# A change to a kernel

A Trainium2 kernel in Tile. Each change is traced through the code before it is run; then its result is given, and at the end why.

## The inputs

The reference program's inputs, by name, type and shape:

~~~text
x: float32 [4, 192, 128, 128]
L0_conv_w_qkv: float32 [768, 192, 1, 1]
L0_conv_w_dw: float32 [768, 1, 3, 3]
L0_conv_w_proj: float32 [192, 192, 1, 1]
L0_conv_w_fc1: float32 [12, 192, 1, 1]
L0_conv_b_fc1: float32 [12]
L0_conv_w_fc2: float32 [192, 12, 1, 1]
L0_conv_b_fc2: float32 [192]
L0_conv_temperature: float32 [8, 1, 1]
L1_conv_pos_w: float32 [192, 1, 3, 3]
L1_conv_pos_b: float32 [192]
L1_conv_qkv_w: float32 [576, 192]
L1_conv_proj_w: float32 [192, 192]
~~~

## The kernel

This version passes the check below. Parts that the changes do not touch are left out, as marked.

~~~python
from contextlib import ExitStack
import concourse.bass as bass
import concourse.tile as tile
from concourse import mybir
from concourse._compat import with_exitstack
F32 = mybir.dt.float32
BF16 = mybir.dt.bfloat16
AF = mybir.ActivationFunctionType
ALU = mybir.AluOpType
AX = mybir.AxisListType
B, C, H, W = 4, 192, 128, 128
HEADS0 = 8
# ... lines 13 to 15 left out
HALF = 96
G = 64
NG = 3
RB = 4
NB = H // RB
PX = RB * W
RING = 12
RING_V = 16
SPARE = 3
NT = 9
HD1 = 32
ROW = NG * 4 * NT
PARTED = (slice(0, 60), slice(64, 112))
QR = 28
STRIP = 32
ENGINES = "PE DVE POOL ACT SP DMA".split()
class Schedule:
    LATENCY = 0.2
    def __init__(self, change, change_rank):
        self.ops, self.pools = [], {}
        self.change, self.change_rank = change, change_rank
    def add(self, engine, rank, cost, run, after=(), shape=None, latency=LATENCY):
        op = dict(engine=engine, rank=rank, cost=cost, run=run, shape=shape, latency=latency, seq=len(self.ops))
        op.update(after=list(after), first=[], users=[], issued=[])
        self.ops.append(op)
        return op
    def hold(self, pool, bufs, first, last):
        self.pools.setdefault((pool, bufs), []).append((first, last))
    def order(self):
        import heapq
        for (_, bufs), held in self.pools.items():
            held.sort(key=lambda h: (h[0]["rank"], h[0]["seq"]))
            for i, (first, _) in enumerate(held):
                if i >= bufs:
                    first["after"] += held[i - bufs][1]
                if i and held[i - 1][0] is not first:
                    first["first"].append(held[i - 1][0])
        for op in self.ops:
            op["left"] = len(op["after"]) + len(op["first"])
            for o in op["after"]:
# ... lines 56 to 69 left out
        while events:
# ... lines 71 to 75 left out
            for engine, ops in ready.items():
# ... lines 77 to 88 left out
                for o in op["users"]:
                    release(o, end + op["latency"] * (o["engine"] != engine))
# ... lines 91 to 93 left out
def runs(n, dy, size, reflect):
    p, i = divmod(n, NB)
    out = []
    for o in range(RB):
        r = i * RB + o + dy
        if not 0 <= r < H:
            if not reflect:
                continue
            r = -r if r < 0 else 2 * (H - 1) - r
        at = (p * H + r) % size
        if out and out[-1][2] + out[-1][1] == o:
            nxt = out[-1][0] + out[-1][1]
            if nxt % size == at and nxt < size + SPARE:
                out[-1][1] += 1
                continue
        out.append([at, 1, o])
    return out
def reached(n, dy):
    p, i = divmod(n, NB)
    rows = [i * RB + o + dy for o in range(RB)]
    return {p * NB + (-r if r < 0 else 2 * (H - 1) - r if r >= H else r) // RB for r in rows if -4 < r < H + 3}
# ... lines 115 to 117 left out
    def tile(self, shape, dtype, tag, name):
        at = self.given * self.width % self.whole.shape[1]
        self.given += 1
        return self.whole[:, at : at + self.width]
SINGLE = tuple(tuple((r, 1) for r in range(4)) for _ in range(4))
PAIRED = (((0, 2), (2, 2)), ((0, 2), (2, 1), (3, 1)), ((0, 2), (2, 2)), ((0, 1), (1, 2), (3, 1)))
class Rows:
# ... lines 125 to 135 left out
        first, j = self.place(t)
# ... lines 137 to 146 left out
    def spread_taps(self, t, copy):
        band, few = self.bands[t % 3], self.few[t]
        for i in range(4):
            group = slice(i * STRIP, (i + 1) * STRIP)
            copy(band[group, :, :, :, 1 : STRIP - 1], few[:, :, :, :, 1 : STRIP - 1])
            for e, m in ((i, 0), ((i + 1) % 4, STRIP - 1)):
                copy(band[group, e, :, :, m : m + 1], few[:, e, :, :, m : m + 1])
    def first_taps(self):
        for t in range(3):
            self.load_taps(t)
        for t, copy in enumerate((self.nc.vector.tensor_copy, self.nc.scalar.copy, self.nc.gpsimd.tensor_copy)):
            self.spread_taps(t, copy)
    def load_rows(self, t, pieces):
        first, j = self.place(t)
# ... lines 161 to 165 left out
        for e, r, n in pieces:
            c0 = first + j + e * (CH0 // 4)
            to = (r + e) % 4 * STRIP
            self.nc.sync.dma_start(
                self.u[t][to : to + n * STRIP, e].rearrange("p c w -> p (c w)"),
# ... lines 171 to 181 left out
class Stage:
    def __init__(self, ctx, tc, prefix, sbuf, psum, pools={}, change=(0.13, 0.05)):
        self.nc, self.bufs = tc.nc, {**sbuf, **psum}
        self.schedule, self.tiles, self.written, self.readers = Schedule(*change), {}, {}, {}
        self.pools = dict(pools)
        for n, k in self.bufs.items():
            if n in pools:
                continue
            space = dict(space=bass.MemoryType.PSUM) if n in psum else {}
            self.pools[n] = ctx.enter_context(tc.tile_pool(name=prefix + n, bufs=k, **space))
    def hold(self, tag, first, *last):
        self.schedule.hold(tag, self.bufs[tag], first, list(last))
    def tile(self, tag, key, shape=(128, PX), dtype=F32):
        t = self.tiles[key] = self.pools[tag].tile(list(shape), dtype, tag=tag, name="_".join(map(str, key)))
        return t
    def fill(self, kind, m, n, size, op):
        op["after"] += self.readers.get((kind, m, n - size // RB), [])
        self.written[kind, m, n] = [op]
    def read(self, kind, m, n, dy, op):
        for b in reached(n, dy):
            if b // NB == n // NB:
                op["after"] += self.written[kind, m, b]
                self.readers.setdefault((kind, m, b), []).append(op)
    def repeat(self, ring, kind, m, n, size, rank=None):
        if n * RB % size:
            return
        run = lambda: self.nc.scalar.copy(ring[m][:, size : size + SPARE, :], ring[m][:, 0:SPARE, :])
        after = self.written[kind, m, n] + self.readers.get((kind, m, n - size // RB), [])
        rank = after[0]["rank"] + 0.01 if rank is None else rank
        self.written[kind, m, n].append(self.schedule.add("ACT", rank, 0.55, (run,), after))
    def run(self, tc):
        with tc.manual_schedule():
            for op in self.schedule.order():
                f, *args = op["run"]
                f(*args)
def rows3(t):
    return t.rearrange("p (r w) -> p r w", w=W)
SMALL = "same same_row fold fold_rows ones ident temp".split()
FULL, COLS, ROWS, QUADS, QUARTERS = "128x128", "128x64", "64x128", "128x32", "64x64"
HALVES = [slice(0, G), slice(G, 128)]
EXTRA = 2 * B * CH0 + B
SM = EXTRA + B * 2 * CH0
# ... lines 224 to 230 stand in the diff
    "shared_pair": (-10.5337, 0),
    "first_half0_0": (-11.0801, 0),
    "second_half0_0": (-9.1745, 0),
    "qkev0_0": (-12.2520, 0),
    "qkst0_0": (-12.2622, 0),
    "first_half1_0": (-10.6217, 0),
    "second_half1_0": (-11.4242, 0),
    "qkev1_0": (-12.1789, 0),
    "qkst1_0": (-5.5430, 0),
    "first_half2_0": (-10.7952, 0),
    "second_half2_0": (-8.3455, 0),
    "qkev2_0": (-12.1932, 0),
    "qkst2_0": (-19.1101, 0),
    "first_half_v_0": (-10.8873, 0),
# ... lines 245 to 271 left out
    "tap": (-12.1176, 0),
    "vst0": (-11.5571, 0),
    "centre1": (-9.3757, 0),
    "side": (-10.4725, 0.19535),
    "side_sum": (-11.0068, 0.00009),
    "vst1": (-12.1054, 0),
}
PLACES = {
    "loads": (0.5697, 0),
    "h_product0": (-0.8250, 0),
    "h_evict0": (0.7179, 0),
    "h_product1": (-0.2901, 0),
    "h_evict1": (4.5043, 0),
    "h_product2": (-0.7755, 0),
    "h_evict2": (-0.2139, 0),
    "centre": (5.7183, 0),
    "tap": (2.8884, 0.19030),
# ... lines 289 to 294 stand in the diff
    "side2": (1.6271, 0.00019),
    "side_rows2": (1.4785, 0),
    "side_sum1": (10.8296, 0),
    "side_sum2": (5.4172, 0),
    "kv0": (1.7866, 0.00185),
    "kvev0": (-0.0330, 0.01478),
    "kv1": (3.2540, 0.00019),
    "kvev1": (-2.0029, 0),
    "kv2": (2.4499, 0),
    "kvev2": (1.1258, 0),
    "query0": (2.8659, 0),
    "prod0": (2.9696, 0),
    "query1": (3.3887, 0),
    "prod1": (3.0988, 0),
# ... lines 309 to 314 left out
    "top": (6.6680, 0),
    "below": (5.0643, 0),
    "exponential": (10.6231, 0),
    "total": (-2.1855, 0),
    "divide": (3.8560, 0),
    "part0": (-5.1709, 0),
    "rest": (-2.3314, 0),
    "part1": (-0.0711, 0),
    "part2": (1.6351, 0),
    "turn": (4, 0),
# ... lines 325 to 336 left out
def channel_attention_then_dilated_attention(ctx: ExitStack, tc: tile.TileContext, d, out: bass.AP):
# ... lines 338 to 347 left out
        mix1.append(const.tile([128, C], F32, tag=f"mix1{b}", name=f"mix1{b}"))
        mix2.append(const.tile([128, C], F32, tag=f"mix2{b}", name=f"mix2{b}"))
    for p in range(B // 2):
        biases.append(const.tile([128, NG], F32, tag=f"bias{p}", name=f"bias{p}"))
    qk_dram = dram.tile([H, 2 * C, B, W], F32, tag="qk_dram", name="qk_dram")
    v_dram = dram.tile([B // 2, 128, H, 2, W], F32, tag="v_dram", name="v_dram")
    v2_dram = dram.tile([B, G, H, W], F32, tag="v2_dram", name="v2_dram")
    wts2, xv_p = (ctx.enter_context(tc.tile_pool(name=n, bufs=1)) for n in ("p2w", "p2xv"))
    lent = xv_p.tile([128, XV * PX], F32, tag="lent", name="lent")
    with ExitStack() as early:
        band_p, u_p, few_p = (
            early.enter_context(tc.tile_pool(name=n, bufs=k)) for n, k in (("pab", 1), ("pau", 2), ("pax", 2))
        )
        rows = Rows(nc, d["bands"], qk_dram, few_p, band_p, u_p, lent)
# ... lines 362 to 375 left out
        def load_mix(b):
            nc.sync.dma_start(mix2[b][0:G], d["wp2"])
# ... lines 378 to 387 left out
def project(tc, x, load, other_loads, ahead, dwv, sums, qk_dram, v_dram, v2_dram):
    nc = tc.nc
    with ExitStack() as ctx:
        wts = ctx.enter_context(tc.tile_pool(name="p1w", bufs=1))
        wx, wx2 = (load(wts, n) for n in ("wx", "wx2"))
        stage = Stage(ctx, tc, "p1", dict(xt=4, xs=2, us=6, v=3, v2=3, side=3, ring=1), dict(pu=6, pa=1), change=(0.2, 3.9276))
        rings = stage.pools["ring"]
        vboth = rings.tile([128, RING + SPARE, 2, W + 2], F32, tag="vboth", name="vboth")
        ring = [vboth[:, :, 0], vboth[:, :, 1]]
        ring.append(rings.tile([128, RING + SPARE, W + 2], F32, tag="ring2", name="ring2"))
        for r in ring:
            nc.gpsimd.memset(r[:, :, 0 : W + 2 : W + 1], 0.0)
        stored = plan_projection(nc, stage, x, wx, wx2, dwv, vboth, ring, sums, qk_dram, v_dram, v2_dram)
        for t in range(3):
            for e in range(4):
                for r, n in (SINGLE if t else PAIRED)[e]:
                    run = (ahead.load_rows, t, [(e, r, n)])
                    stage.schedule.add("SP", -99 + t, 0.6, run, stored)
        for i, run in enumerate(other_loads):
            stage.schedule.add("SP", 8 + i, 0.5, run)
        stage.run(tc)
def plan_projection(nc, stage, x, wx, wx2, dwv, vboth, ring, sums, qk_dram, v_dram, v2_dram):
    add, hold, tile_of, tiles = stage.schedule.add, stage.hold, stage.tile, stage.tiles
    mm = nc.tensor.matmul
    flat = lambda a: a.rearrange("c h w -> c (h w)")
    def place(n):
        p, i = divmod(n, NB)
        return 2 * p, slice(i * RB, (i + 1) * RB)
    def loads(n):
        im0, rows = place(n)
        t = tile_of("xt", ("xt", n), (128, 3, PX))
        nc.sync.dma_start(t[:, 0:2, :], x[im0 : im0 + 2, 0:128, rows, :].rearrange("b c h w -> c b (h w)"))
        for im in range(2):
            nc.sync.dma_start(t[HALVES[im], 2, :], flat(x[im0 + im, 128:C, rows, :]))
        if n % 2:
            other = tile_of("xs", ("xs", n))
            for im in range(2):
                nc.sync.dma_start(other[HALVES[1 - im]], flat(x[im0 + im, 128:C, rows, :]))
    def first_half(n, mt):
        for im in range(2):
            pu = tile_of("pu", ("pu", n, mt, im))
            mm(pu, wx[:, mt * 128 : (mt + 1) * 128], tiles["xt", n][:, im, :], start=True, stop=False)
    def second_half(n, mt):
        for im in range(2):
            w = wx2[HALVES[im], mt * 128 : (mt + 1) * 128]
            mm(tiles["pu", n, mt, im], w, tiles["xt", n][HALVES[im], 2, :], start=False, stop=True)
    def shared_pair(n):
        for e in range(2):
            to = tile_of("pu", ("pu", n + e, 3, 2))
            of = tiles["xs", n + 1] if e else tiles["xt", n][:, 2, :]
            for im in range(2):
                half = HALVES[(im + e) % 2]
                mm(to[HALVES[im]], wx2[half, 2 * C + 128 :], of[half], start=True, stop=False)
    def shared_tile(n):
        for im in range(2):
            to = tiles["pu", n, 3, 2][HALVES[im]]
            mm(to, wx[:, 2 * C + 128 :], tiles["xt", n][:, im, :], start=False, stop=True)
    def qk_evict(n, mt, im):
        us = tiles.get(("us", n, mt)) or tile_of("us", ("us", n, mt), (128, RB, 2, W))
        nc.scalar.copy(us[:, :, im, :], rows3(tiles.pop(("pu", n, mt, im))))
    def qk_store(n, mt):
        im0, rows = place(n)
        nc.sync.dma_start(
            qk_dram[rows, mt * 128 : (mt + 1) * 128, im0 : im0 + 2, :].rearrange("h c b w -> c h (b w)"),
            tiles.pop(("us", n, mt)).rearrange("p h b w -> p h (b w)"),
        )
    def v_evict(n, m):
        at = n * RB % RING
        nc.scalar.copy(ring[m][:, at : at + RB, 1 : W + 1], rows3(tiles.pop(("pu", n, 3, m))))
    by_row = lambda a: a.rearrange("p r b w -> p (r b) w")
    def centre(n, shared):
        at = n * RB % RING
        if shared:
            to, of = rows3(tile_of("v2", ("v", n, True))), ring[2][:, at : at + RB, 1 : W + 1]
        else:
            to, of = tile_of("pa", ("pa", n), (128, RB, 2, W)), vboth[:, at : at + RB, :, 1 : W + 1]
            to, of = by_row(to), by_row(of)
        nc.scalar.activation(to, of, AF.Copy, scale=dwv[:, 2 if shared else 0, 4:5])
    def tap(n, t, last):
        acc = tiles["pa", n]
        to = tile_of("v", ("v", n, False), (128, RB, 2, W)) if last else acc
        for at, length, o in runs(n, t // 3 - 1, RING, False):
            nc.vector.scalar_tensor_tensor(
                by_row(to[:, o : o + length]),
                by_row(vboth[:, at : at + length, :, t % 3 : t % 3 + W]),
                dwv[:, 0, t : t + 1],
                by_row(acc[:, o : o + length]),
                ALU.mult,
                ALU.add,
            )
    def side(n, t):
        to = tile_of("side", ("side", n, t))
        for at, length, o in runs(n, t // 3 - 1, RING, False):
            nc.scalar.activation(
# ... lines 482 to 484 left out
                scale=dwv[:, 2, t : t + 1],
            )
    def side_sum(n, t):
        v, z = rows3(tiles["v", n, True]), rows3(tiles.pop(("side", n, t)))
        reach = runs(n, t // 3 - 1, RING, False)
        rows = slice(reach[0][2], reach[-1][2] + reach[-1][1])
        nc.gpsimd.tensor_add(v[:, rows, :], v[:, rows, :], z[:, rows, :])
    def v_store(n, shared):
        im0, rows = place(n)
# ... lines 494 to 498 left out
        for im in range(2):
# ... lines 500 to 511 left out
    def at(name, n, k=0):
        first, step = PLACES1.get(name) or PLACES1[f"{name}_{n % 2}"]
        return n + first + step * k
    load_ops, pairs, stored = {}, {}, []
    def plan_products(n):
        if n % 2 == 0:
            for m in (n, n + 1):
                load_ops[m] = add("SP", at("loads", m), 0.5, (loads, m), latency=6.0)
            two = [load_ops[n], load_ops[n + 1]]
# ... lines 521 to 542 left out
        last = add("PE", at("shared1", n), 0.86, (shared_tile, n), [shared], COLS)
# ... lines 544 to 557 left out
        for im in range(2):
# ... lines 559 to 561 left out
        for im in range(2):
            w = wx2[HALVES[im], 2 * C : 2 * C + 128]
            mm(tiles["pu", n, 3, im], w, tiles["xt", n][HALVES[im], 2, :], start=False, stop=True)
    def plan_conv(n):
        prev = first = add("ACT", at("centre0", n), 1.1, (centre, n, False), latency=0.3)
        for j, t in enumerate(AROUND):
            prev = add("DVE", at("tap", n, j), 1.24, (tap, n, t, j == 7), [prev])
# ... lines 569 to 575 left out
        prev = first = add("ACT", at("centre1", n), 0.66, (centre, n, True))
        stage.read("u", 2, n, 0, first)
        for j, t in enumerate(AROUND):
            sd = add("ACT", at("side", n, j), 0.64, (side, n, t))
            stage.read("u", 2, n, t // 3 - 1, sd)
            prev = add("POOL", at("side_sum", n, j), 1.28, (side_sum, n, t), [sd, prev])
# ... lines 582 to 590 left out
def gate_bias(nc, st, ps_g, p, xsum, xcol, xrow, wl, wl2, dwl, fc1T, bfc1, fc2T, bfc2, wprojI, wprojT, bias):
# ... lines 592 to 594 left out
    sums = lambda name: ps_g.tile([128, SM], F32, tag="sm", name=name)
# ... lines 596 to 599 left out
    reach = small([128, 3, 3, 3], "reach")
# ... lines 601 to 610 left out
    for im in range(2):
        half = slice(im * G, (im + 1) * G)
        pl = sums(f"pl{p}_{im}")[:HALF, : 2 * NT].rearrange("p (m t) -> p m t", m=2)
        for m in range(2):
            cols = slice(m * HALF, (m + 1) * HALF)
# ... lines 616 to 637 left out
    for im in range(2):
        half = slice(im * G, (im + 1) * G)
        for to, cols in ((pb[:, im : im + 1], slice(0, 128)), (pb[half, 2:3], slice(128, C))):
# ... lines 641 to 643 left out
def channel_attention(tc, d, load, qk_dram, mix1, mix2, rows, gates):
    nc = tc.nc
    with ExitStack() as ctx:
# ... lines 647 to 652 left out
        def bank(name, shape):
            taken.append(name)
            of = ps_x if len(taken) % 7 == 0 and len(taken) > 14 else ps_c
            return of.tile(shape, F32, tag="pc", name=name)
# ... lines 657 to 664 left out
        def convolve(band, u, e, c, pc, dx):
            to, of = shifted(dx)
# ... lines 667 to 679 left out
        def squares(hd, which, stats):
            flat = stats.rearrange("p b c s -> p (b c) s")
# ... lines 682 to 704 left out
        def cut_convolved(hd, edges, us, taps):
            pcut = {edge: bank(f"pcut{hd}_{edge}", [128, B, W]) for edge in edges}
            for dx in (1, 0, 2):
                to, of = shifted(dx)
# ... lines 709 to 721 left out
        def cut_kept(edge, pcut, us):
            s_cut = us[edge][:, 0].rearrange("p (b w) -> p b w", w=W)
            nc.scalar.copy(s_cut, pcut[edge])
            return s_cut
        def cut_turned(hd, edge, s_cut):
# ... lines 727 to 730 left out
            of = turned.rearrange("p b (k h c) -> p (b k) h c", k=2, h=2)[:, :, :, :CH0]
            nc.scalar.copy(
                cut.rearrange("p b k (h c) -> p (b k) h c", h=2), of[:, :, ::-1, :] if edge % 2 else of
            )
            return cut
        def cut_squares(cut, sums, done):
# ... lines 737 to 739 left out
            for which, sq in enumerate(sums):
# ... lines 741 to 744 left out
        def products(hd, q, sq, k, sk, us, taps, done):
            gram = bank(f"gram{hd}", [128, B, W])[:, :, : 2 * CH0]
            cuts, two = [], 2 * CH0
            pcut = {}
            for b in range(B):
                for v in range(W // 4):
                    if (b, v) == (1, W // 8) and mixes:
                        mixes.pop()()
                    if (b, v) == (3, W // 8):
                        sums = ps_s.tile([128, SM], F32, tag="sm", name=f"sm{hd}")
                        extra = sums[:two, EXTRA:].rearrange("p (b c) -> p b c", b=B)
                        for im in range(B):
                            for edge, cut in enumerate(cuts):
# ... lines 758 to 760 left out
                    for e in range(2):
                        pair = lambda a: a[:, b, 2 * v + e].rearrange("p c w -> p (c w)")
                        nc.tensor.matmul(
                            gram[e * G : e * G + two, b, :], pair(q), pair(k), start=v == 0, stop=v == W // 4 - 1
# ... lines 765 to 772 left out
            own = st.tile([two, B, CH0], F32, tag="own", name=f"own{hd}")
            other = st.tile([two, B, CH0], F32, tag="other", name=f"other{hd}")
            for r, to in enumerate((own, other)):
                pick_row = small["same_row"][:, r : r + 1].unsqueeze(1).to_broadcast([two, B, CH0])
                mine = extra.rearrange("p b (h r c) -> p b h r c", h=2, r=2)[:, :, :, r, :]
                by_half = lambda a: a.rearrange("p b (h c) -> p b h c", h=2)
                nc.vector.tensor_mul(by_half(to), mine, by_half(pick_row))
            nc.vector.tensor_add(own, own, other)
            kept = st.tile([128, B, CH0, 2], F32, tag="kept", name=f"kept{hd}")
            for e in range(2):
                rows = slice(e * G, e * G + two)
                nc.vector.tensor_mul(
                    kept[rows],
                    gram[rows].rearrange("p b (c w) -> p b c w", w=2),
                    small["same"][rows].unsqueeze(1).unsqueeze(1).to_broadcast([two, B, CH0, 2]),
                )
                nc.vector.reduce_sum(part[rows], kept[rows].rearrange("p b c w -> p (b c) w"), axis=AX.X)
            sm = sums[:CH0]
            nc.tensor.matmul(
                sm[:, B * CH0 : 2 * B * CH0], small["ones"][:, :CH0], sk.rearrange("p b c -> p (b c)"), start=True, stop=True
            )
            for b in range(B):
                nc.tensor.matmul(
                    sm[:, 2 * B * CH0 + b : 2 * B * CH0 + b + 1], sq[:, b, :], small["ones"][:, :1], start=True, stop=True
                )
            nc.tensor.matmul(sm[:, : B * CH0], small["fold"], part, start=True, stop=False)
            nc.tensor.matmul(
                sm[:, : B * CH0], small["fold_rows"], own.rearrange("p b c -> p (b c)"), start=False, stop=True
            )
            by_image = lambda a: a.rearrange("p (b c) -> p b c", b=B)
            nc.vector.tensor_copy(logits[:, :, hd % 2, :CH0], by_image(sm[:, : B * CH0]))
            nc.vector.tensor_copy(nk[:, :, hd % 2, :], by_image(sm[:, B * CH0 : 2 * B * CH0]))
            nc.vector.tensor_copy(nq[:, :, hd % 2], sm[:, 2 * B * CH0 : EXTRA])
        def finish(hd):
# ... lines 807 to 817 left out
            top, tot = (fin.tile([CH0, B], F32, tag=t, name=f"{t}{hd}") for t in ("top", "tot"))
            nc.vector.tensor_reduce(top, rows, AX.X, ALU.max)
            nc.vector.tensor_sub(rows, rows, wide(top))
# ... lines 821 to 826 left out
        def mix(hd):
            low = min(max(128 - hd * CH0, 0), CH0)
            pm = ps_s.tile([128, SM], F32, tag="sm", name=f"pm{hd}")[:, :C]
            for b in range(B):
                mine = slice(b * STRIP, (b + 1) * STRIP)
# ... lines 832 to 834 left out
            for b in range(B):
# ... lines 836 to 838 left out
                if low < CH0:
                    at = G + hd * CH0 + low - 128
                    nc.gpsimd.dma_start(mix2[b][at : at + CH0 - low], mixed[first + low : first + CH0])
        opening, pending, mixes = [gate(ps_s) for gate in gates], [], []
        def step(works):
            while works:
                try:
                    return next(works[0])
                except StopIteration:
                    works.pop(0)
# ... lines 849 to 851 left out
        def head(hd):
            fulls, stats = [], []
            for which, pool in enumerate((q_p, k_p)):
                fulls.append(pool.tile([128, B, W // 2, CH0, 2], F32, tag="conv", name=f"conv{which}_{hd}"))
                stats.append(st.tile([128, B, CH0, 6], F32, tag=f"stats{which}", name=f"stats{which}_{hd}"))
            order = sorted((0.75 * n + k, n, dx) for n in range(2 * CH0) for k, dx in enumerate((1, 0, 2)))
            pcs, sums = {}, []
            for _, n, dx in order:
                which, j, e = n // CH0, n % CH0 // 4, n % 4
                if dx == 1:
                    pcs[n] = bank(f"pc{hd}_{n}", [128, B, W])
# ... lines 863 to 866 left out
                evicted(fulls[which], stats[which], e * (CH0 // 4) + j, pcs.pop(n))
# ... lines 868 to 885 left out
        with tc.manual_schedule(engines={mybir.EngineType.PE, mybir.EngineType.SP, mybir.EngineType.Pool}):
# ... lines 887 to 890 left out
            while pending:
                step(pending)
            for left in mixes:
                left()
def second_pass(tc, x, w2, xv_p, mix1, mix2, biases, v_dram, v2_dram, out):
    nc = tc.nc
    with ExitStack() as ctx:
        pool = lambda name, bufs, **kw: ctx.enter_context(
            tc.tile_pool(name=name, bufs=bufs, **kw)
        )
        stage = Stage(
            ctx,
            tc,
            "p2",
# ... lines 905 to 911 stand in the diff
        add, hold, tile_of, tiles = stage.schedule.add, stage.hold, stage.tile, stage.tiles
        fill, read, repeat, written = stage.fill, stage.read, stage.repeat, stage.written
        rings = pool("p2r", 1)
        wp1, wq1, wq2, wkv, wkv2, wo, wo2, posw, posb, pick, order, spread, unit = (w2[n] for n in SECOND)
        nc.vector.tensor_scalar_add(posw[:, :, 4], posw[:, :, 4], 1.0)
        def ring_of(name, rows, width):
            return rings.tile([128, rows + SPARE, width], F32, tag=name, name=name)
        hboth = rings.tile([128, RING + SPARE, 2, W + 2], F32, tag="hboth", name="hboth")
        hring = [hboth[:, :, 0], hboth[:, :, 1], ring_of("hring2", RING, W + 2)]
        kring = [ring_of(f"kring{g}", RING, W + 2 * g + 2) for g in range(NG)]
        vring = [ring_of(f"vring{g}", RING_V, W + 2 * g + 2) for g in range(NG)]
        for r in hring:
            nc.gpsimd.memset(r[:, :, 0 : W + 2 : W + 1], 0.0)
        def at(name, n, k=0):
            first, step = PLACES[name]
            return n + first + step * k
        mm = nc.tensor.matmul
        def loads(n, j, im):
            p, i = divmod(n, NB)
            rows = slice(i * RB, (i + 1) * RB)
            flat = lambda a: a.rearrange("c h w -> c (h w)")
            t = tile_of("xv", ("xv", n, j, im))
            if j < 2:
                of = v_dram[p, :, rows, im, :] if j else x[2 * p + im, 0:128, rows, :]
                nc.sync.dma_start(rows3(t), of)
                return
            for e, of in enumerate((x[2 * p + im, 128:C], v2_dram[2 * p + im])):
                nc.sync.dma_start(t[HALVES[e]], flat(of[:, rows, :]))
        def h_product(n, m, j):
            p = n // NB
            ps = tile_of("pc", ("ph", n, m)) if j == 0 else tiles["ph", n, m]
            for im in range(2):
# ... lines 944 to 946 left out
                to, cols = (ps, slice(0, 128)) if m < 2 else (ps[HALVES[im]], slice(128, C))
                mm(to, w[:, cols], tiles["xv", n, j, im], start=j == 0, stop=j == 2)
        def h_evict(n, m):
            at = n * RB % RING
            nc.scalar.activation(
                hring[m][:, at : at + RB, 1 : W + 1],
                rows3(tiles.pop(("ph", n, m))),
                AF.Identity,
                bias=biases[n // NB][:, m : m + 1],
            )
        def plan_h(n):
            loaded = [
                [add("SP", at("loads", n, j), 0.1, (loads, n, j, im), latency=6.0) for im in range(2)]
# ... lines 960 to 962 left out
            for m in range(3):
                us, shape = (0.86, FULL) if m < 2 else (0.96, COLS)
                ops = [add("PE", at(f"h_product{m}", n, j), us, (h_product, n, m, j), shape=shape) for j in range(3)]
                for j, op in enumerate(ops):
                    op["after"] += ops[j - 1 : j] if j else []
                    for im in range(2):
                        if m in (im, 2):
                            op["after"].append(loaded[j][im])
                            used[j][im].append(op)
                ev = add("ACT", at(f"h_evict{m}", n), 0.62, (h_evict, n, m), [ops[2]])
                fill("h", m, n, RING, ev)
                repeat(hring, "h", m, n, RING)
                hold("pc", ops[0], ev)
            for j in range(3):
# ... lines 977 to 998 stand in the diff
        def moved(n, k, t):
# ... lines 1000 to 1015 stand in the diff
            for at, length, o in runs(n, ty - 1, RING, False):
                nc.scalar.activation(
                    rows3(to[:, tx, :])[:, o : o + length, :],
                    hring[2][:, at : at + length, tx : tx + W],
                    AF.Identity if (ty, tx) == (1, 1) else AF.Copy,
                    bias=posb[:, 2:3] if (ty, tx) == (1, 1) else 0.0,
                    scale=posw[:, 2, 3 * ty + tx : 3 * ty + tx + 1],
                )
        def side_rows(n, ty):
            reach = runs(n, ty - 1, RING, False)
            px = slice(reach[0][2] * W, (reach[-1][2] + reach[-1][1]) * W)
            nc.gpsimd.dma_start(
                tiles["side", n, 1][:, :, px], tiles.pop(("side", n, ty))[:, :, px], accum_op=ALU.add
            )
        def side_sum(n, tx):
            three = tiles["side", n, 1]
            if tx == 1:
                y = tile_of("y2", ("y", n, 2))
                nc.gpsimd.tensor_add(y, three[:, 0, :], three[:, 1, :])
                return
            y = tiles["y", n, 2]
            nc.gpsimd.tensor_add(y, y, tiles.pop(("side", n, 1))[:, 2, :])
        def summed_by_transfer(rank, us, run, after):
            issue = add("POOL", rank, 0.7, run, after)
# ... lines 1040 to 1060 stand in the diff
                for tx in range(3):
                    sd = add("ACT", at(f"side{ty}", n, tx), 0.72, (side, n, ty, tx), firsts.get(ty, [])[-1:])
                    read("h", 2, n, ty - 1, sd)
                    firsts.setdefault(ty, []).append(sd)
                if j:
                    after = [firsts[1][-1], firsts[ty][-1], *sums[-1:]]
                    sums.append(summed_by_transfer(at(f"side_rows{ty}", n), 5.8, (side_rows, n, ty), after))
                    hold("side", firsts[ty][0], sums[-1])
            for tx in (1, 2):
                sums.append(add("POOL", at(f"side_sum{tx}", n), 1.26, (side_sum, n, tx), sums[-1:]))
            hold("middle", firsts[1][0], sums[-1])
            return [sums[-2], two, both, [both, sums[-1]]]
        def kv_product(n, pair, j):
            w = wkv[:, pair, :]
            for im in range(2):
                key = ("pkv", n, pair, im)
                if j == 0:
                    mm(rows3(tile_of("pc", key)), w, tiles["y", n, im], start=True, stop=False)
# ... lines 1079 to 1081 left out
        def ring_rows(n, kind, g):
            ring, size = (kring, RING) if kind == "k" else (vring, RING_V)
            at = n * RB % size
            return ring, size, ring[g][:, at : at + RB, :], g + 1
        def kv_evict(n, pair, im, e, kind, g):
            _, _, rows, pad = ring_rows(n, kind, g)
            nc.scalar.copy(rows[HALVES[im], :, pad : pad + W], rows3(tiles["pkv", n, pair, im])[HALVES[e]])
        def reflect(n, kind, g):
            _, _, rows, pad = ring_rows(n, kind, g)
            nc.scalar.copy(rows[:, :, 0:pad], rows[:, :, 2 * pad : pad : -1])
            nc.scalar.copy(rows[:, :, pad + W :], rows[:, :, pad + W - 2 : W - 2 : -1])
        PAIRS = ((("k", 0), ("k", 1)), (("v", 0), ("v", 1)), (("k", 2), ("v", 2)))
        def plan_kv(n, y):
            used = []
            for pair in (0, 1, 2):
                a = add("PE", at(f"kv{pair}", n), 1.72, (kv_product, n, pair, 0), [y[2]], FULL)
                b = add("PE", at(f"kv{pair}", n, 1), 0.86, (kv_product, n, pair, 1), [a] + y[3], ROWS)
# ... lines 1099 to 1101 left out
                for im in range(2):
                    for e, (kind, g) in enumerate(groups):
# ... lines 1104 to 1106 left out
                    hold("pc", a, *(ops[-1] for ops in evs))
                for e, (kind, g) in enumerate(groups):
# ... lines 1109 to 1112 left out
                    bd = add("ACT", u, 0.45, (reflect, n, kind, g), evs[e] + evs[e][0]["after"])
# ... lines 1114 to 1116 left out
        def windows(ring, size, n, g, t):
            dil = g + 1
            dy, dx = (t // 3 - 1) * dil, (t % 3) * dil
            for at, length, o in runs(n, dy, size, True):
                yield ring[g][:, at : at + length, dx : dx + W], slice(o * W, (o + length) * W)
        def query(n, g, j):
            q = tile_of("q", ("q", n, g)) if j == 0 else tiles["q", n, g]
# ... lines 1124 to 1127 left out
            for im in range(2):
                mm(rows3(q[HALVES[im]]), wq1[:, g * G : (g + 1) * G], tiles["y", n, im], start=True, stop=False)
        def prod(n, g, ty):
            to = tile_of("prod", ("prod", n, g, ty), (128, 3, PX))
            for win, px in windows(kring, RING, n, g, 3 * ty):
                three = bass.AP(tensor=win.tensor, offset=win.offset, ap=[win.ap[0], [g + 1, 3], *win.ap[1:]])
                q = rows3(tiles["q", n, g][:, px])
                nc.vector.tensor_mul(
                    to[:, :, px].rearrange("p t (r w) -> p t r w", w=W),
# ... lines 1137 to 1139 left out
        def pick_sums(n, row):
            sc = tile_of("sc", ("sc", n)) if row == 0 else tiles["sc", n]
            for k in range(4 * row, min(4 * row + 4, NG * NT)):
                quad = k % 4
                mm(
                    sc[quad * 32 : (quad + 1) * 32, :],
# ... lines 1146 to 1150 left out
        def plan_scores(n, y):
            prods, used, picks = [], [], []
            for g in range(NG):
                a = add("PE", at(f"query{g}", n), 1.0, (query, n, g, 0), [y[2]], COLS)
                b = add("PE", at(f"query{g}", n, 1), 0.45, (query, n, g, 1), [a] + y[3], QUARTERS)
                used += [a, b]
                mine = []
                for ty in range(3):
                    op = add("DVE", at(f"prod{g}", n, ty), 1.67, (prod, n, g, ty), [b])
                    read("k", g, n, (ty - 1) * (g + 1), op)
                    mine.append(op)
                hold("q", a, *mine)
                prods += mine
            for row in range(7):
                of = prods[4 * row // 3 : min(4 * row + 3, NG * NT - 1) // 3 + 1]
                op = add("PE", at(f"pick{row % 2 * (row < 6)}", n, row // 2), 0.86, (pick_sums, n, row), of, QUADS)
                op["after"] += picks[-1:]
                picks.append(op)
            for k, op in enumerate(prods):
                hold("prod", op, picks[(3 * k + 2) // 4])
            return used, picks
        nh = RB * NG
        taps = lambda a: a.rearrange("p (q t) -> p q t", t=NT)
        wide = lambda a: a.unsqueeze(2).to_broadcast([128, 4 * nh, NT])
        parts = [rings.tile([128, nh, NT, 3, 4], BF16, tag=f"parts{k}", name=f"parts{k}") for k in range(1)]
# ... lines 1176 to 1183 stand in the diff
            s_sb = tiles.pop(("s_sb", n))
            st = tiles["st", n] = tile_of("sc", ("st", n))[:, : 4 * nh * NT]
            for r in range(RB):
                mm(st[:, r * ROW : (r + 1) * ROW], s_sb[:, r * W : (r + 1) * W], order, start=True, stop=True)
        def top(n):
            nc.vector.tensor_reduce(tile_of("mx", ("mx", n), (128, 4 * nh)), taps(tiles["st", n]), AX.X, ALU.max)
        def below(n):
            nc.vector.tensor_sub(taps(es[n % len(es)]), taps(tiles.pop(("st", n))), wide(tiles.pop(("mx", n))))
        def exponential(n):
            e = taps(es[n % len(es)])
            nc.scalar.activation(e, e, AF.Exp, scale=HD1**-0.5)
        def total(n):
            sm = tile_of("sm", ("sm", n), (128, 4 * nh))
            nc.vector.reduce_sum(sm, taps(es[n % len(es)]), axis=AX.X)
            nc.vector.reciprocal(sm, sm)
        def divide(n):
            e = taps(es[n % len(es)])
            nc.gpsimd.tensor_mul(e, e, wide(tiles.pop(("sm", n))))
        def part0(n):
            nc.scalar.copy(part(n, 0), whole(n))
        def rest(n):
            nc.gpsimd.tensor_sub(whole(n), whole(n), part(n, 0))
        def part1(n):
            nc.scalar.copy(part(n, 1), whole(n))
# ... lines 1208 to 1222 stand in the diff
                op = add(engine, at(run.__name__, n), us, (run, n), chain[-1:], shape)
                chain.append(op)
                return op
            s = then("ACT", 0.58, evicted_scores)
# ... lines 1227 to 1250 stand in the diff
            ex = tile_of("ex", ("ex", n, g, ty), (128, 3, PX))
            e_sb = tiles["e_sb", n].rearrange("p (r g) w -> p r g w", g=NG)[:, :, g, :]
            for t in range(3 * ty, 3 * ty + 3):
                half = PARTED[t % 2]
                mm(rows3(ex[:, t % 3, :]), spread[half, t, :], e_sb[half], start=True, stop=True)
        def term(n, g, ty):
            ex = tiles.pop(("ex", n, g, ty))
            to = tile_of("term" if ty else "first", ("term", n, g, ty), (128, 3, PX))
            for win, px in windows(vring, RING_V, n, g, 3 * ty):
                three = bass.AP(tensor=win.tensor, offset=win.offset, ap=[win.ap[0], [g + 1, 3], *win.ap[1:]])
                by_row3 = lambda a: a[:, :, px].rearrange("p t (r w) -> p t r w", w=W)
                nc.vector.tensor_mul(by_row3(to), by_row3(ex), three)
        def term_sum(n, g, k):
            add_to = nc.gpsimd.tensor_add
            first = tiles["term", n, g, 0]
            if k < 2:
                add_to(first, first, tiles.pop(("term", n, g, k + 1)))
            elif k == 2:
                add_to(tile_of("acc", ("acc", n, g)), first[:, 0, :], first[:, 1, :])
            else:
                acc = tiles["acc", n, g]
                add_to(acc, acc, tiles.pop(("term", n, g, 0))[:, 2, :])
        def out_product(n, m, g):
            if g == 0:
                for e in range(2 - m):
                    tile_of("pc", ("po", n, m, e))
            acc = tiles["acc", n, g]
            if m:
                for half in HALVES:
                    mm(tiles["po", n, 1, 0][half], wo2[half, g, :], acc[half], start=g == 0, stop=g == NG - 1)
                return
            for im in range(2):
                half = HALVES[im]
                mm(tiles["po", n, 0, im], wo[half, g, :], acc[half], start=g == 0, stop=g == NG - 1)
        def out_evict(n, m, e):
            nc.scalar.copy(tile_of("o", ("o", n, m, e)), tiles.pop(("po", n, m, e)))
        def store(n, m, e):
            p, i = divmod(n, NB)
            rows = slice(i * RB, (i + 1) * RB)
            o = tiles.pop(("o", n, m, e))
# ... lines 1291 to 1295 left out
        def plan_mixed(n, w):
            sums, spreads = [], []
            for g in range(NG):
                terms, prev = [], []
                for ty in range(3):
                    k = 3 * g + ty
                    ex = add("PE", at("expand", n, k), 0.48, (expand, n, g, ty), w, ROWS)
                    tm = add("DVE", at("term", n, k), 1.67, (term, n, g, ty), [ex])
                    read("v", g, n, (ty - 1) * (g + 1), tm)
                    hold("ex", ex, tm)
                    spreads.append(ex)
                    terms.append(tm)
                    if ty:
                        prev = [add("POOL", at("term_sum", n, 4 * g + ty - 1), 3.5, (term_sum, n, g, ty - 1), [tm, *(prev or terms[:1])])]
                        hold("term", tm, prev[0])
                for i in (2, 3):
                    prev.append(add("POOL", at("term_sum", n, 4 * g + i), 1.3, (term_sum, n, g, i), prev[-1:]))
                hold("first", terms[0], prev[-1])
                sums.append((prev[-2], prev[-1]))
            hold("e_sb", w[0], *spreads)
            used = []
            for m in range(2):
                ops = []
                for g in range(NG):
                    after = [sums[g][1]] + ops[-1:]
                    u = at(f"out{m}", n, g)
                    us, shape = (0.45, QUARTERS) if m else (0.87, ROWS)
                    ops.append(add("PE", u, us, (out_product, n, m, g), after, shape))
                used += ops
                for e in range(2 - m):
                    ev = add("ACT", at(f"outev{m}", n, e), 0.58, (out_evict, n, m, e), ops[-1:])
                    hold("pc", ops[0], ev)
                    st = add("SP", at(f"store{m}", n, e), 0.3, (store, n, m, e), [ev], latency=5.0)
                    hold("o", ev, st)
            for g in range(NG):
                hold("acc", sums[g][0], *[op for op in used if op])
        ys, reads = {}, {}
        for n in range(2 * NB + 2):
# ... lines 1334 to 1339 left out
            if n >= 2:
                b = n - 2
                used, picks = plan_scores(b, ys[b])
                first, _, _, _ = ys.pop(b)
                hold("y", begun.pop(b), *(reads[b] + used))
                hold("y2", first, *(reads.pop(b) + used))
                plan_mixed(b, plan_softmax(b, picks))
        stage.run(tc)
def _shapes_only():
# ... lines 1349 to 1351 left out
    fold = np.zeros((2, G, CH0), f)
# ... lines 1353 to 1357 left out
    for t in range(NT):
        for h in range(4):
# ... lines 1360 to 1362 left out
            for part in range(3):
                spread[t % 2 * G + t // 2 * 12 + part * 4 + h, t, h] = 1
    import ml_dtypes
    bf = ml_dtypes.bfloat16
    return {
        "same": np.tile(np.eye(2, dtype=f), (G, 1)),
# ... lines 1369 to 1379 left out
def _laid_out(inputs):
# ... lines 1381 to 1388 left out
    def twice(w):
        g = w.reshape(NG, G, -1).transpose(1, 0, 2)
# ... lines 1391 to 1393 left out
    def rest(w):
        return np.concatenate([w[128:], w[128:]])
    def by_tile(w):
        return np.stack([w[:128], w[:128], rest(w)], axis=1)
# ... lines 1398 to 1409 left out
    out = {
        "x": a["x"],
        "wx": wx[:128],
        "wx2": rest(wx),
        "bands": bands,
        "cuttaps": np.pad(
            cuttaps.reshape(2, 2 * CH0, HEADS0, 2, 3, CH0), ((0, 0), (0, G - 2 * CH0), (0, 0), (0, 0), (0, 0), (0, STRIP - CH0))
        ).reshape(128, HEADS0, 2, 3, STRIP),
        "wl": wq[3 * C :].T[:128],
        "wl2": rest(wq[3 * C :].T),
# ... lines 1420 to 1430 left out
        "posw": by_tile(a["L1_conv_pos_w"].reshape(C, NT)),
        "posb": by_tile(a["L1_conv_pos_b"].reshape(C, 1))[:, :, 0],
# ... lines 1433 to 1458 left out
~~~

## The check

Each version is built for the chip and then run in the instruction-level simulator with its race detector on. The run must end, and the outputs must be finite and agree with the reference within bounds. A version can fail by a data race, a semaphore race, a deadlock, NaN or inf, wrong values, a read of memory that it has not written, or a refusal by the build. The simulator fills memory that was never written with NaN and refuses most reads of bytes that still belong to an earlier tile. Tile gives a tile its slot at its first write; tiles of one tag take their slots in the order in which the code first writes them, while other ready work may be reordered; a deadlock over slots is found when the kernel is built.

## Change 1, to the kernel above

~~~diff
--- before.py
+++ after.py
@@ -224,7 +224,7 @@
 XV = 8
 GATE = "wl wl2 dwl fc1T bfc1 fc2T bfc2 eye wprojT".split()
 SECOND = "wp1 wq1 wq2 wkv wkv2 wo wo2 posw posb pick order spread unit".split()
-SUMMED, MOVED, TAPS = (0, 1, 2, 6, 7, 5), (3, 8), 0.075
+SUMMED, MOVED, TAP = (0, 1, 2, 7, 5), (3, 8, 6), 0.65
 AROUND = (0, 1, 2, 6, 7, 8, 3, 5)
 PLACES1 = {
     "loads": (-10.5941, 0),
@@ -289,6 +289,7 @@
     "moved": (-0.0827, 0),
     "moved_sum0": (3.1492, 0),
     "moved_sum1": (4.7398, 0),
+    "moved_sum2": (4.7398, 0),
     "side1": (1.2593, 0.00003),
     "side0": (0.7171, 0.00011),
     "side_rows0": (2.1868, 0),
@@ -905,7 +906,7 @@
             dict(
                 xv=XV, y=3, y2=3, prod=3, middle=2, side=1, moved=1, first=2, term=2, acc=4, o=2, s_sb=1, mx=2, sm=2, e_sb=2,
             ),
-            dict(pc=2, ex=1, q=1, tp=1, sc=1),
+            dict(pc=2, ex=1, q=1, pa=1, sc=1),
             dict(xv=xv_p),
             (0.12, 1.6704),
         )
@@ -977,22 +978,27 @@
                 for im in range(2):
                     hold("xv", loaded[j][im], *used[j][im])
         by_row = lambda a: a.rearrange("p r b w -> p (r b) w")
-        def centre(n):
+        def centre(n, im):
             at = n * RB % RING
-            to, of = tile_of("y", ("y", n), (128, RB, 2, W)), hboth[:, at : at + RB, :, 1 : W + 1]
-            for im in range(2):
-                tiles["y", n, im] = to[:, :, im, :]
             nc.scalar.activation(
-                by_row(to), by_row(of), AF.Identity, bias=posb[:, 0:1], scale=posw[:, 0, 4:5]
+                rows3(tile_of("pa", ("pa", n, im))),
+                hboth[:, at : at + RB, im, 1 : W + 1],
+                AF.Identity,
+                bias=posb[:, 0:1],
+                scale=posw[:, 0, 4:5],
             )
-        def tap(n, t):
-            to = acc = tiles["y", n]
+        def tap(n, im, t, last):
+            acc = to = rows3(tiles["pa", n, im])
+            if last:
+                if not im:
+                    tile_of("y", ("y", n), (128, RB, 2, W))
+                to = tiles["y", n, im] = tiles["y", n][:, :, im, :]
             for at, length, o in runs(n, t // 3 - 1, RING, False):
                 nc.vector.scalar_tensor_tensor(
-                    by_row(to[:, o : o + length]),
-                    by_row(hboth[:, at : at + length, :, t % 3 : t % 3 + W]),
+                    to[:, o : o + length],
+                    hboth[:, at : at + length, im, t % 3 : t % 3 + W],
                     posw[:, 0, t : t + 1],
-                    by_row(acc[:, o : o + length]),
+                    acc[:, o : o + length],
                     ALU.mult,
                     ALU.add,
                 )
@@ -1000,16 +1006,16 @@
             to = tile_of("moved", ("moved", n), (128, 2, RB, 2, W)) if k == 0 else tiles["moved", n]
             for at, length, o in runs(n, t // 3 - 1, RING, False):
                 nc.scalar.activation(
-                    by_row(to[:, k, o : o + length]),
+                    by_row(to[:, min(k, 1), o : o + length]),
                     by_row(hboth[:, at : at + length, :, t % 3 : t % 3 + W]),
                     AF.Copy,
                     scale=posw[:, 0, t : t + 1],
                 )
         def moved_sum(n, k):
-            reach = runs(n, MOVED[1 - k] // 3 - 1, RING, False)
+            reach = runs(n, MOVED[k] // 3 - 1, RING, False)
             flat = lambda a: a[:, reach[0][2] : reach[-1][2] + reach[-1][1]].rearrange("p r b w -> p (r b w)")
             of = tiles["moved", n]
-            nc.gpsimd.dma_start(flat(tiles["y", n] if k else of[:, 0]), flat(of[:, 1 - k]), accum_op=ALU.add)
+            nc.gpsimd.dma_start(flat(of[:, 0] if k else tiles["y", n]), flat(of[:, 1 if k else 0]), accum_op=ALU.add)
         def side(n, ty, tx):
             key = ("side", n, ty)
             to = tile_of("middle" if ty == 1 else "side", key, (128, 3, PX)) if tx == 0 else tiles[key]
@@ -1040,21 +1046,25 @@
             return add("DMA", rank + 0.01, us, (lambda: None,), [issue], latency=2.0)
         begun = {}
         def plan_conv(n):
-            prev = first = add("ACT", at("centre", n), 1.25, (centre, n), latency=0.3)
-            for m in range(2):
-                read("h", m, n, 0, first)
-            for j, t in enumerate(SUMMED):
-                prev = add("DVE", at("tap", n, j), 1.19, (tap, n, t), [prev])
-                for m in range(2):
-                    read("h", m, n, t // 3 - 1, prev)
-            begun[n] = first
-            two, mvs = prev, []
+            last = []
+            for im in range(2):
+                prev = first = add("ACT", at("centre", n, im), 0.65, (centre, n, im), last[-1:], latency=0.3)
+                read("h", im, n, 0, first)
+                for j, t in enumerate(SUMMED):
+                    prev = add("DVE", at("tap", n, len(SUMMED) * im + j), TAP, (tap, n, im, t, j == len(SUMMED) - 1), [prev])
+                    read("h", im, n, t // 3 - 1, prev)
+                hold("pa", first, prev)
+                last.append(prev)
+            begun[n] = last[0]
+            two, mvs, both = prev, [], []
             for k, t in enumerate(MOVED):
-                mvs.append(add("ACT", at("moved", n, k), 1.15, (moved, n, k, t), mvs[-1:]))
+                mvs.append(add("ACT", at("moved", n, k), 1.15, (moved, n, k, t), (both if k == 2 else mvs)[-1:]))
                 for m in range(2):
                     read("h", m, n, t // 3 - 1, mvs[k])
-            both = summed_by_transfer(at("moved_sum0", n), 4.0, (moved_sum, n, 0), mvs)
-            both = summed_by_transfer(at("moved_sum1", n), 4.0, (moved_sum, n, 1), [both, two])
+                if k:
+                    after = [mvs[k], mvs[0], *both]
+                    both = [summed_by_transfer(at(f"moved_sum{k - 1}", n), 4.0, (moved_sum, n, k), after)]
+            both = summed_by_transfer(at("moved_sum2", n), 4.0, (moved_sum, n, 0), [*both, two])
             hold("moved", mvs[0], both)
             firsts, sums = {}, []
             for j, ty in enumerate((1, 0, 2)):
@@ -1176,8 +1186,6 @@
         es = [rings.tile([128, nh * 4 * NT], F32, tag=f"e{k}", name=f"e{k}") for k in range(1)]
         part = lambda n, s: parts[n % len(parts)][:, :, :, s, :]
         whole = lambda n: es[n % len(es)].rearrange("p (q f t) -> p q t f", f=4, t=NT)
-        across = stage.pools["tp"].tile([128, 4, W], F32, tag="tp", name="across")
-        nc.vector.memset(across, 0.0)
         def evicted_scores(n):
             nc.scalar.copy(tile_of("s_sb", ("s_sb", n)), tiles.pop(("sc", n)))
         def by_pixel(n):
@@ -1208,15 +1216,16 @@
         def part2(n):
             nc.gpsimd.tensor_sub(part(n, 2), whole(n), part(n, 1))
         def turn(n, i):
+            across = tile_of("q", ("across", n, i), (128, 4, W))
             for k in range(4):
                 of = parts[n % len(parts)][:, 4 * i + k].rearrange("p t s f -> p (t s f)")
-                for rows, cols in zip(PARTED, (slice(0, 60), slice(60, 108))):
+                for rows, cols in zip((slice(0, G), PARTED[1]), (slice(0, G), slice(60, 108))):
                     mm(across[rows, k, :], of[:, cols], unit, start=True, stop=True)
         def turned(n, i):
             if i == 0:
                 tile_of("e_sb", ("e_sb", n), (128, nh, W), BF16)
             rows = slice(0, PARTED[1].stop)
-            nc.scalar.copy(tiles["e_sb", n][rows, 4 * i : 4 * i + 4, :], across[rows])
+            nc.scalar.copy(tiles["e_sb", n][rows, 4 * i : 4 * i + 4, :], tiles.pop(("across", n, i))[rows])
         def plan_softmax(n, picks):
             chain = [picks[-1]]
             def then(engine, us, run, shape=None):
@@ -1227,24 +1236,24 @@
             hold("sc", picks[0], s)
             st = then("PE", 0.9, by_pixel, FULL)
             hold("s_sb", s, st)
-            mx = then("DVE", 0.57, top)
+            mx = then("DVE", 0.63, top)
             lo = then("DVE", 0.55, below)
             hold("sc", st, lo)
             hold("mx", mx, lo)
             then("ACT", 1.2, exponential)
-            sm = then("DVE", 0.9, total)
+            sm = then("DVE", 0.99, total)
             dv = then("POOL", 0.95, divide)
             hold("sm", sm, dv)
-            p0 = then("ACT", 0.55, part0)
-            then("POOL", 1.05, rest)
-            then("ACT", 0.55, part1)
-            p2 = then("POOL", 1.05, part2)
+            p0 = then("ACT", 0.86, part0)
+            then("POOL", 1.28, rest)
+            then("ACT", 0.86, part1)
+            p2 = then("POOL", 1.28, part2)
             stage.schedule.hold("e", len(es), lo, [p2])
             out = []
             for i in range(nh // 4):
-                a = add("PE", at("turn", n, i), 0.45, (turn, n, i), [p2], COLS)
+                a = add("PE", at("turn", n, i), 0.45, (turn, n, i), [p2, *out[-1:]], COLS)
                 out.append(add("ACT", at("turned", n, i), 0.58, (turned, n, i), [a, *out[-1:]]))
-                hold("tp", a, out[-1])
+                hold("q", a, out[-1])
             stage.schedule.hold("parts", len(parts), p0, [a])
             return out
         def expand(n, g, ty):
~~~

### Trace

1. The diff in order.
 - Constants: SUMMED loses tap 6, MOVED becomes (3, 8, 6), and TAPS gives way to the cost `TAP`.
 - PLACES gains "moved_sum2".
 - The PSUM pools swap `tp=1` for `pa=1`.
 - `centre` and `tap` work per image in a "pa" tile; the last tap writes "y".
 - `moved` and `moved_sum` take a third tap through plane 1 of "moved".
 - `plan_conv` is rewritten around these.
 - The constant `across` tile and its memset go; `turn` takes a "q" tile and widens its first matmul to 64 columns.
 - `turned` pops that tile. Costs change, turns are chained, and the hold moves from "tp" to "q".

2. Does PSUM fit? A (128, PX) F32 tile is 512 × 4 = 2048 bytes, one bank. The count is pc 2, ex 3 (three PX), q 1, pa 1, sc 1, which gives 8 of 8 banks. `across` at (128, 4, W) is also 2048 bytes, so the "q" slot does not grow.

3. Are all nine taps applied once? Centre is 4, SUMMED gives 0, 1, 2, 7, 5 and MOVED gives 3, 8, 6. The union is 0 to 8 with no repeat.

4. Is "y" written in full by the last tap? It is t=5, and 5//3 - 1 = 0, so `runs` never clips.
 - n=0 has at=0, four rows; n=2 has at=8, rows 8 to 11.
 - n=32 (p=1) has 128 % 12 = 8, again one run. n=63 starts at 252 % 12 = 0.
 - All four rows of each image are therefore written from acc plus the tap.
 - Clipped taps (n=0, t=0: o starts at 1) add in place in "pa", where row 0 keeps the centre value that `centre` wrote.

5. Is the name order right? For im=0 the last tap runs `tile_of("y", ("y", n), ...)` and sets tiles["y", n, 0]. For im=1 it reads tiles["y", n]. The im=1 centre has `last[-1:]` in its after list, so the tile exists. `kv_product` and `query` read tiles["y", n, im]; they follow y[2], the final transfer, which follows `two`, the last im=1 tap. `begun[n] = last[0]` is the true first write of "y", so the hold starts at the right op.

6. "pa" has one slot. `hold("pa", first, prev)` is called per image with equal centre ranks (step 0), so seq orders im=0 first. The next centre waits for the previous last tap. The im=0 last tap can wait for a "y" slot, freed by block n-3's readers; these need no later "pa" tile than that of their own neighbours, so no loop shows.

7. Are the operands legal? `scalar_tensor_tensor` reads hboth (SBUF), a [P,1] scalar and acc. The Trainium skill's PSUM page allows VectorE one PSUM tensor input and 4-byte writes; acc is the only one and it is F32. ScalarE writes F32 to PSUM, also allowed. GpSimd and DMA touch only "moved" and "y", both SBUF.

8. Does splitting by image lose a dependency on the ring? `centre` and `tap` for im read `hboth[..., im, ...]` only, and `read("h", im, ...)` records exactly that. Since `h_evict(n, m)` fills hring[m], which is hboth's plane m, the fill of block n+3 waits on the matching readers.

9. The moved planes, by hand:
 - k=0: t=3 fills plane 0, all rows. k=1: t=8 fills plane 1 with dy=+1.
 - `moved_sum(n, 1)`: reach of MOVED[1]=8, plane 0 += plane 1, after mvs[1] and mvs[0].
 - k=2: t=6 fills plane 1, with `min(k, 1)`, after `both[-1:]`, the transfer's end. `moved_sum(n, 2)` again adds plane 1 to plane 0, after mvs[2] and the first transfer.
 - `moved_sum(n, 0)`: reach of t=3, all rows, y += plane 0, after that transfer and `two`.
 At i=31 both dy=+1 taps cover rows 0 to 2, so each sum reads only rows the matching activation wrote. Could the accumulates overlap? The DMA page warns that a write landing between an accumulate's read and its write is lost. Here each next one touches the same tile bytes, for which Tile emits the semaphore wait. Ranks moved_sum0, 1 and 2 all exist.

10. With the memset gone, are e_sb rows 60 to 63 defined? `turn` now writes rows 0:64 from columns 0:64 and rows 64:112 from 60:108. `turned` copies rows 0:112, each one written for k=0 to 3. Rows 60 to 63 hold duplicates of columns 60 to 63, which `part0` fills. `expand` takes PARTED halves, 0:60 and 64:112, so the duplicates are never multiplied. i=0, 1, 2 cover 12 rows of e_sb, matching nh = 12.

11. Do the repeated start flags in one bank matter? Each matmul in `turn` is a whole group with start and stop, so clearing bits loses nothing. A following `query` starts each half with start=True; the halves lie in different quadrants.

12. Can the shared "q" slot deadlock? Holds sort by rank: query0(n+1) at n+3.87, three turns of n at n+4, query1(n+1) at n+4.39. Each first write waits for the last reader of the tile before it.
 - turn(n) then waits on query0(n+1)'s prods, which need k of block n+2 from kv0(n+2), rank n+3.79. Nothing among these needs turn(n), unless out_product(n) precedes kv0(n+2) in "pc", since `po` depends on turn(n).
 - Also, query2(n) must rank below n+4, since turn(n) needs picks that need query2(n).
 The places of query2 and out0/out1 are left out, so neither order can be checked here. Among turns, a_i follows the preceding `turned` through `out[-1:]`, which matches the hold.

13. "parts" is released by `[a]`, the third turn, which is chained after the others, so parts are not overwritten early. e_sb's hold still begins at w[0], the first `turned`.

14. Leftovers: the printed code names neither TAPS nor pool "tp" again; `by_row` is still defined before `moved`. The last reader of `across` pops it once per (n, i).

15. Weighing: data paths, bounds, operands and banks close. The riskiest new access is the turn's write into the "q" bank; Tile's wait for the earlier tile's readers closes it for memory. What remains is a slot-order cycle through the unprinted ranks. The forecast is a pass, with such a cycle the main alternative.

Verdict before the run: it passes the check (chance of passing: 77 in 100).

### Result

The version passed the check.

## Why change 1 passed

A near version read memory that it had not written, or went out of bounds:

~~~text
RuntimeError: Attempt to read data for sbuf tensor y_31_27545 (id: 2231) accessed memory that's potentially conflicting with
  - y_28_26600 (line 195, id: 2129)
~~~

From that version to this one:

~~~diff
--- before.py
+++ after.py
@@ -225,5 +225,5 @@
 GATE = "wl wl2 dwl fc1T bfc1 fc2T bfc2 eye wprojT".split()
 SECOND = "wp1 wq1 wq2 wkv wkv2 wo wo2 posw posb pick order spread unit".split()
-SUMMED, MOVED, TAP = (0, 1, 2, 6, 7), (3, 8, 5), 0.65
+SUMMED, MOVED, TAP = (0, 1, 2, 7, 5), (3, 8, 6), 0.65
 AROUND = (0, 1, 2, 6, 7, 8, 3, 5)
 PLACES1 = {
~~~

The easiest place to break was the first write of "y". The taps now accumulate in "pa", and only the last one has `to = tiles["y", n, im]`, so that single tap must cover all four rows. `tap` loops over `runs(n, t // 3 - 1, RING, False)`, which skips rows outside the image. `SUMMED, MOVED, TAP = (0, 1, 2, 7, 5), (3, 8, 6), 0.65` ends in t=5. Since 5//3 - 1 = 0, nothing is clipped at any n.

The near version ended SUMMED in 7, and 7//3 - 1 = 1. At n=31, i=31, rows 124 to 127 ask for 125 to 128. Row 128 is skipped, so row 3 of "y" stays unwritten for both images. With `y=3`, block 31 takes the slot of block 28, which is the pair that the message names: y_31 over y_28. The reader is likely `moved_sum(n, 0)`: its reach comes from t=3, all four rows, and its accumulate reads "y".

The rule is in the message: the simulator refuses most reads of a tile where the bytes still belong to an earlier tile. Before the change, `centre` wrote all of "y" first, so any tap order was safe. Now the order of SUMMED carries that duty.

The trace in hindsight. The forecast was right. Step 4 decided it, by taking the last tap as t=5 and finding that `runs` never clips; the near run confirms that this is where a different order fails. Step 12 left the slot order among "q" and "pc" open because the places of query2 and out0/out1 are left out; the pass settles it: the build found no cycle. The pass also bears out the steps on PSUM space and on the ranks. On the chip the accumulating transfers of step 9 are not run.

To carry over. When accumulation moves to a scratch tile and only the last tap writes the result tile, check that this tap covers every row at the image edges, since the order of the tap list then decides whether the tile is fully written.
